# A change to a kernel

A Trainium2 kernel in raw Bass for eight cores. Each change is traced through the code before it is run; then its result is given, and at the end why.

## The inputs

From the reference program:

~~~python
kernel_name = 'mk_lm_tower_d1_tok_ids2048_r4_bf4629'
~~~

The reference program's inputs, by name, type and shape, before any split over the cores:

~~~text
x: int32 [16, 128]
L0_tok_E: float32 [32000, 128]
L0_tok_P: float32 [512, 128]
L0_attn_w_in: float32 [2560, 512]
L0_attn_w_out: float32 [512, 512]
L0_ffn_gate_W_packed: int32 [4096, 256]
L0_ffn_gate_scales: float32 [4096, 16]
L0_ffn_up_W_packed: int32 [4096, 256]
L0_ffn_up_scales: float32 [4096, 16]
L0_ffn_down_W_packed: int32 [512, 2048]
L0_ffn_down_scales: float32 [512, 128]
~~~

## The kernel

This version passes the check below.

~~~python
from contextlib import ExitStack
import concourse.bass as bass
from concourse import mybir
F32 = mybir.dt.float32
F16 = mybir.dt.float16
F8 = mybir.dt.float8e4
I32 = mybir.dt.int32
U32 = mybir.dt.uint32
U16 = mybir.dt.uint16
U8 = mybir.dt.uint8
ALU = mybir.AluOpType
ACT = mybir.ActivationFunctionType
AX_X = mybir.AxisListType.X
P = 128
CORES = 8
SEQS, SEQ_LEN = 16, 128
VOCAB, D_EMBED, D = 32000, 128, 512
MLP = 4096
HEAD_DIM, CHUNK = 32, 64
TT = SEQS // CORES
TOK = TT * SEQ_LEN
KT = D // P
CT = D // P
UNITS = 2
UC = CT // UNITS
UCP = UC * P
W = UC * TOK
Q, K, V, A, G = range(5)
RMS_EPS, LN_EPS = 1.1920928955078125e-07, 1e-05
A_LO, A_HI, PREFIX_LO = 0.6, 0.9995, 1e-06
GROUPS = 8
GW = MLP // GROUPS
MATS = 3
BLKS = 16
REP = P // BLKS
WORDS = 2 * GW
SLOTS = 4
PACKED_SLOTS = 3
STEPS = 2 * GROUPS
F_EXP, X_EXP, I_EXP = 12, 11, -11
CODE_UNIT = 64.0
PIECES = [(0, Q), (1, Q), (0, A), (0, K), (0, V), (1, A), (1, K), (1, V), (0, G), (1, G)]
PIECE_OF = {piece: i for i, piece in enumerate(PIECES)}
N_PIECES = len(PIECES)
WC_SLOTS = 5
FOLD_BANK, PIECE_BANK, PIECE_BANKS = 2, 4, 3
IOTA_BANK, PT_BANK, MEAN_BANK, EMB_BANK = 6, 5, 3, 4
RATE_BANK = SUM_BANK = WARM_BANK = 7
X2_BANK, GATE_BANK = 2, 4
WARM_FIRST, WARM_P = 6, 2
HEADS = P // HEAD_DIM
SUMS = UC * TT * HEADS
OUT_TILES = [(0, 0, D), (1, 0, D // 2), (1, D // 2, D // 2)]
FIRST_STEPS = 2
INTER_SLOTS, DOWN_LAG = 3, 2
def bank_of(i):
    return PIECE_BANK + i % PIECE_BANKS
class Steps:
    def __init__(self, eng, sem):
        self.eng, self.sem, self.n = eng, sem, 0
    def mark(self, instruction):
        instruction.then_inc(self.sem, 1)
        self.n += 1
        return self.n
    def wait(self, n):
        self.eng.wait_ge(self.sem, n)
    def run(self, instruction):
        self.wait(self.mark(instruction))
def lm_layer(nc, ids, table, p_rows, w_in, w_out, all_scales, packed, scale_parts, out):
    with ExitStack() as ctx:
        def sb(name, shape, dt):
            return ctx.enter_context(nc.sbuf_tensor(name, shape, dt))
        def sem(name):
            return ctx.enter_context(nc.semaphore(name))
        h = sb("h", [P, TT, D], F32)
        x2T = sb("x2T", [P, 2, KT, TOK], F16)
        xn2 = sb("xn2", [P, TT, 2, 2, P], F32)
        packed_sb = sb("packed_sb", [P, PACKED_SLOTS, MATS * WORDS], U8)
        codes = sb("codes", [P, 2, 2, MATS * WORDS], U8)
        sign = sb("sign", [P, MATS * WORDS], U8)
        scl = sb("scl", [P, 2, 2, MATS, GW], F16)
        wc = sb("wc", [P, WC_SLOTS, UCP], F32)
        w_out_sb = sb("w_out_sb", [P, CT, D], F32)
        w_elems = 2 * MATS * 2 * WORDS
        w0 = sb("w0", [P, w_elems], F16)
        w1 = sb("w1", [P, w_elems], F16)
        early = sb("early", [P, w_elems], F32)
        half = w_elems // 2
        slots = [t.rearrange("p (s m i w) -> p s m i w", s=2, m=MATS, i=2)
                 for t in (w0[:, :], w1[:, :], early[:, 0:half].bitcast(F16), early[:, half:].bitcast(F16))]
        at_p = N_PIECES * KT * UCP
        w_in_sb = early[:, 0:at_p].rearrange("p (j k c) -> p j k c", j=N_PIECES, k=KT)
        p_sb = early[:, at_p:at_p + D].rearrange("p (k e) -> p k e", k=KT)
        pc = early[:, at_p + D:at_p + 2 * D].rearrange("p (k e) -> p k e", k=KT)
        pt_sb = early[:, at_p + 2 * D:at_p + 3 * D]
        at_e = at_p + 3 * D
        emb = early[:, at_e:at_e + TT * P].rearrange("p (t e) -> p t e", t=TT)
        embs = early[:, at_e + TT * P:at_e + 2 * TT * P].rearrange("p (t e) -> p t e", t=TT)
        scales_sb = w1[:, 0:2 * MATS * GW].bitcast(F32).rearrange("p (m w) -> p m w", m=MATS)
        parts_sb = w1[:, 2 * MATS * GW:4 * MATS * GW].rearrange("p (s m w) -> p s m w", s=2, m=MATS)
        region = sb("region", [P, 8 * UNITS * W], F32)
        def unit_buffer(i):
            at = i * UNITS * W
            return region[:, at:at + UNITS * W].rearrange("p (u w) -> p u w", u=UNITS)
        tk, vs, sa, sg, qs, qr, mem, starts = (unit_buffer(i) for i in range(8))
        th = region[:, 0:2 * W].rearrange("p (b w) -> p b w", b=2)
        inter = region[:, 2 * W:(2 + INTER_SLOTS) * W].bitcast(F16)\
            .rearrange("p (b s w) -> p b s w", b=INTER_SLOTS, s=2)
        emb_t = sb("emb_t", [P, TOK], F32)
        embs_t = sb("embs_t", [P, TOK], F32)
        ident = sb("ident", [P, P], F32)
        iota = sb("iota", [P, P], F32)
        ones = sb("ones", [P, P], F32)
        mean = sb("mean", [P, P], F32)
        p_sum = sb("p_sum", [P, P], F32)
        head_mask = sb("head_mask", [P, HEADS], F32)
        rms = sb("rms", [P, UNITS, SUMS], F32)
        bias = sb("bias", [P, 4], F32)
        warm = sb("warm", [P, 4], F32)
        zeros = sb("zeros", [P, W], F16)
        ids_sb = sb("ids_sb", [P, TT], I32)
        ids_f = sb("ids_f", [P, 2, TT], F32)
        rows = sb("rows", [P, TT], I32)
        pmax = sb("pmax", [P, MATS], F32)
        gmax = sb("gmax", [P, MATS], F32)
        p2 = sb("p2", [P, MATS], F32)
        s_w = sb("s_w", [P, MATS], F32)
        s_up = sb("s_up", [P, MATS], F32)
        undo = sb("undo", [P, 4], F32)
        stats = sb("stats", [P, 2, TT, 6], F32)
        mv = sb("mv", [P, 2, TT, 2], F32)
        shift = sb("shift", [P, TT], F32)
        rstd = sb("rstd", [P, 2, TT], F32)
        ps = ctx.enter_context(nc.psum_tensor("ps", [P, 8, W], F32))
        ids_in, p_in, scales_in, w_out_in = sem("ids_in"), sem("p_in"), sem("scales_in"), sem("w_out_in")
        emb_in = [sem(f"emb_in{t}") for t in range(TT)]
        w_in_in = [sem(f"w_in_in{j}") for j in range(N_PIECES)]
        packed_in = [sem(f"packed_in{s}") for s in range(PACKED_SLOTS)]
        parts_stored, out_stored = sem("parts_stored"), sem("out_stored")
        scl_in = [sem(f"scl_in{s}") for s in range(2)]
        zeros_ready, ones_ready, iota_turned, ident_ready, mask_ready, rows_ready = (
            sem("zeros_ready"), sem("ones_ready"), sem("iota_turned"), sem("ident_ready"), sem("mask_ready"),
            sem("rows_ready"))
        p_summed, p_turned, pt_copied, mean_made, pc_ready = (
            sem("p_summed"), sem("p_turned"), sem("pt_copied"), sem("mean_made"), sem("pc_ready"))
        starts_zero, norm_ready, pool_zero, pmax_ready, gmax_ready, s_up_ready, scales_scaled, parts_ready, undo_ready = (
            sem("starts_zero"), sem("norm_ready"), sem("pool_zero"), sem("pmax_ready"), sem("gmax_ready"), sem("s_up_ready"), sem("scales_scaled"),
            sem("parts_ready"), sem("undo_ready"))
        emb_turned, emb_copied, h_made, var_ready, std_ready, embs_ready, embs_turned, embs_copied = (
            sem("emb_turned"), sem("emb_copied"), sem("h_made"), sem("var_ready"), sem("std_ready"),
            sem("embs_ready"), sem("embs_turned"), sem("embs_copied"))
        wc_made, wc_copied, piece_made = sem("wc_made"), sem("wc_copied"), sem("piece_made")
        q_squared, q_copied, sum_made, rms_ready, rms_inverted, rate_ready, rate_turned, q_normed = (
            sem("q_squared"), sem("q_copied"), sem("sum_made"), sem("rms_ready"), sem("rms_inverted"),
            sem("rate_ready"), sem("rate_turned"), sem("q_normed"))
        a_sig, k_tanh, v_copied, g_sig, y_ready = (
            sem("a_sig"), sem("k_tanh"), sem("v_copied"), sem("g_sig"), sem("y_ready"))
        attn_made, xn2_ready, x2_turned, x2_hi, x2_done, h_copied = (
            sem("attn_made"), sem("xn2_ready"), sem("x2_turned"), sem("x2_hi"), sem("x2_done"), sem("h_copied"))
        codes_ready, val_made, w_ready, step_used = (
            sem("codes_ready"), sem("val_made"), sem("w_ready"), sem("step_used"))
        gate_made, up_made, gelu_done, inter_ready, inter_hi, inter_done = (
            sem("gate_made"), sem("up_made"), sem("gelu_done"), sem("inter_ready"), sem("inter_hi"),
            sem("inter_done"))
        down_made, out_ready = sem("down_made"), sem("out_ready")
        dve_step = sem("dve_step")
        block = ctx.enter_context(nc.Block())
        def flat(ap):
            return ap.rearrange("p a b -> p (a b)")
        def turned(bank):
            return ps[:, bank, :].rearrange("p (k s) -> p k s", k=KT)
        def tile_tokens(t):
            return slice(t * SEQ_LEN, (t + 1) * SEQ_LEN)
        def unit_tokens(ap, t):
            return ap[:, t * UCP:(t + 1) * UCP]
        @block.sync
        def _(sp):
            def load_w_in(j):
                sp.dma_start(flat(w_in_sb[:, j]), w_in[j]).then_inc(w_in_in[j], 16)
            def load_packed(g):
                if g >= PACKED_SLOTS:
                    sp.wait_ge(codes_ready, g - PACKED_SLOTS + 1)
                sp.dma_start(packed_sb[:, g % PACKED_SLOTS, :], packed[g]).then_inc(packed_in[g % PACKED_SLOTS], 16)
            sp.dma_start(ids_sb[:, :], ids).then_inc(ids_in, 16)
            sp.dma_start(flat(p_sb), p_rows).then_inc(p_in, 16)
            load_w_in(0)
            sp.wait_ge(rows_ready, 1)
            load_w_in(1)
            sp.wait_ge(pool_zero, 1)
            sp.dma_start(flat(scales_sb), all_scales).then_inc(scales_in, 16)
            load_w_in(2)
            load_packed(0)
            load_w_in(3)
            load_packed(1)
            for j in range(4, N_PIECES):
                load_w_in(j)
            sp.dma_start(flat(w_out_sb), w_out).then_inc(w_out_in, 16)
            for g in range(2, GROUPS):
                load_packed(g)
            for i, (t, first, count) in enumerate(OUT_TILES):
                sp.wait_ge(out_ready, i + 1)
                sp.dma_start(out[t][:, first:first + count], h[:, t, first:first + count]).then_inc(out_stored, 16)
            sp.wait_ge(out_stored, 16 * len(OUT_TILES))
        @block.gpsimd
        def _(pool):
            def load_scales(g):
                src = scale_parts[g].unsqueeze(1).broadcast_to([BLKS, REP, 2 * MATS * GW])
                nc.gpsimd.dma_start(scl[:, g % 2].rearrange("p s m w -> p (s m w)"), src)\
                    .then_inc(scl_in[g % 2], 16)
            nc.gpsimd.memset(flat(starts), 0.0).then_inc(starts_zero, 1)
            pool.wait_ge(rows_ready, 1)
            for t in range(TT):
                nc.gpsimd.indirect_dma_start(
                    out=emb[:, t, :], out_offset=None, in_=table,
                    in_offset=bass.IndirectOffsetOnAxis(ap=rows[:, t:t + 1].bitcast(U32), axis=0),
                ).then_inc(emb_in[t], 16)
            nc.gpsimd.memset(gmax[:, :], 0.0).then_inc(pool_zero, 1)
            pool.wait_ge(pool_zero, 1)
            nc.gpsimd.partition_all_reduce(undo[:, 0:MATS], gmax[:, :], P,
                                           bass.bass_isa.ReduceOp.max).then_inc(pool_zero, 1)
            pool.wait_ge(pool_zero, 2)
            pool.wait_ge(pmax_ready, 1)
            nc.gpsimd.partition_all_reduce(gmax[:, :], pmax[:, :], P,
                                           bass.bass_isa.ReduceOp.max).then_inc(gmax_ready, 1)
            pool.wait_ge(parts_ready, 1)
            nc.gpsimd.dma_start(scale_parts.rearrange("g b w -> (g b) w"),
                                parts_sb.rearrange("p s m w -> p (s m w)")).then_inc(parts_stored, 16)
            pool.wait_ge(parts_stored, 16)
            load_scales(0)
            load_scales(1)
            for g in range(2, GROUPS):
                pool.wait_ge(w_ready, MATS * (g - 1))
                load_scales(g)
        @block.scalar
        def _(act):
            def convert(g, m):
                act.wait_ge(codes_ready, g + 1)
                if g == 1 and m == 0:
                    act.wait_ge(parts_stored, 16)
                if g == 2 and m == 0:
                    act.wait_ge(attn_made, TT)
                if g >= SLOTS and m == 0:
                    act.wait_ge(step_used, 2 * (g - SLOTS + 1))
                src = codes[:, g % 2].rearrange("p i (m w) -> p i m w", m=MATS)[:, :, m, :].bitcast(F8)
                nc.scalar.activation(slots[g % SLOTS][:, 1, m], src, ACT.Copy, scale=CODE_UNIT)\
                    .then_inc(val_made, 1)
            def piece(u, section):
                i = PIECE_OF[u, section]
                act.wait_ge(piece_made, i + 1)
                return ps[:, bank_of(i), :]
            def copy_emb(t):
                act.wait_ge(emb_turned, t + 1)
                nc.scalar.activation(emb_t[:, tile_tokens(t)], ps[:, EMB_BANK + t, 0:P], ACT.Copy)\
                    .then_inc(emb_copied, 1)
            def copy_embs(t):
                act.wait_ge(embs_turned, t + 1)
                nc.scalar.activation(embs_t[:, tile_tokens(t)], ps[:, EMB_BANK + t, 0:P], ACT.Copy)\
                    .then_inc(embs_copied, 1)
            def copy_wc(i):
                act.wait_ge(wc_made, i + 1)
                if i >= WC_SLOTS:
                    act.wait_ge(piece_made, i - WC_SLOTS + 1)
                nc.scalar.activation(wc[:, i % WC_SLOTS, :], ps[:, FOLD_BANK + i % 2, 0:UCP], ACT.Copy)\
                    .then_inc(wc_copied, 1)
            def first_std(t):
                act.wait_ge(var_ready, t + 1)
                nc.scalar.activation(rstd[:, 0, t:t + 1], mv[:, 0, t, 1:2], ACT.Sqrt, bias=bias[:, 1:2])\
                    .then_inc(std_ready, 1)
            def square(u):
                nc.scalar.activation(qr[:, u, :], piece(u, Q), ACT.Square).then_inc(q_squared, 1)
            def query(u):
                nc.scalar.activation(qs[:, u, :], piece(u, Q), ACT.Copy).then_inc(q_copied, 1)
            def rates(u):
                act.wait_ge(rms_inverted, 1)
                nc.scalar.activation(qr[:, u, :].rearrange("p (h e) -> p h e", e=HEAD_DIM),
                                     rms[:, u, :].unsqueeze(2).broadcast_to([P, SUMS, HEAD_DIM]), ACT.Copy)\
                    .then_inc(rate_ready, 1)
            def decay(u):
                nc.scalar.activation(sa[:, u, :], piece(u, A), ACT.Sigmoid, bias=bias[:, 0:1]).then_inc(a_sig, 1)
            def key(u):
                nc.scalar.activation(tk[:, u, :], piece(u, K), ACT.Tanh).then_inc(k_tanh, 1)
            def value(u):
                nc.scalar.activation(vs[:, u, :], piece(u, V), ACT.Copy).then_inc(v_copied, 1)
            def last_gate(t):
                act.wait_ge(piece_made, N_PIECES + t)
                src = ps[:, bank_of(N_PIECES - 1 + t), 0:UCP]
                nc.scalar.activation(unit_tokens(sg[:, 1, :], t), src, ACT.Sigmoid).then_inc(g_sig, 1)
            def second_std(t):
                act.wait_ge(var_ready, TT + t + 1)
                nc.scalar.activation(rstd[:, 1, t:t + 1], mv[:, 1, t, 1:2], ACT.Sqrt, bias=bias[:, 3:4],
                                     scale=2.0 ** (-2 * X_EXP)).then_inc(std_ready, 1)
            def second_norm(t):
                act.wait_ge(norm_ready, t + 1)
                for i in range(2):
                    src = ps[:, t, :].rearrange("p (b h r i) -> p i h b r", b=BLKS, h=2, i=2)[:, i]
                    dst = xn2[:, t, :, i, :].rearrange("p h (b r) -> p h b r", b=BLKS)
                    last = nc.scalar.activation(dst, src, ACT.Identity, bias=shift[:, t:t + 1],
                                                scale=rstd[:, 1, t:t + 1])
                last.then_inc(xn2_ready, 1)
            def x2_high(t):
                act.wait_ge(x2_turned, t + 1)
                nc.scalar.activation(x2T[:, 0, :, tile_tokens(t)], turned(X2_BANK + t), ACT.Copy).then_inc(x2_hi, 1)
            def copy_h(t):
                act.wait_ge(norm_ready, t + 1)
                nc.scalar.activation(h[:, t, :], ps[:, t, :], ACT.Copy).then_inc(h_copied, 1)
            def ffn_gelu(s):
                act.wait_ge(gate_made, s + 1)
                if s >= 2:
                    act.wait_ge(inter_done, s - 1)
                nc.scalar.activation(th[:, s % 2, :], ps[:, GATE_BANK + 2 * (s % 2), :], ACT.Gelu_apprx_tanh,
                                     scale=undo[:, 0:1]).then_inc(gelu_done, 1)
            def ffn_high(s):
                act.wait_ge(inter_ready, s + 1)
                if s >= INTER_SLOTS:
                    act.wait_ge(step_used, s - INTER_SLOTS + 1)
                nc.scalar.activation(inter[:, s % INTER_SLOTS, 0, :], th[:, s % 2, :], ACT.Copy).then_inc(inter_hi, 1)
            act.wait_ge(zeros_ready, 1)
            nc.scalar.activation(warm[:, 0:1], bias[:, 0:1], ACT.Sqrt)
            act.wait_ge(p_turned, 1)
            nc.scalar.activation(pt_sb, ps[:, PT_BANK, :], ACT.Copy).then_inc(pt_copied, 1)
            copy_wc(0)
            copy_emb(0)
            copy_emb(1)
            first_std(0)
            first_std(1)
            copy_wc(1)
            copy_embs(0)
            copy_embs(1)
            square(0)
            copy_wc(2)
            square(1)
            act.wait_ge(s_up_ready, 1)
            act.wait_ge(scales_in, 16)
            for m in range(MATS):
                nc.scalar.activation(parts_sb[:, 0, m, :], scales_sb[:, m, :], ACT.Copy, scale=s_up[:, m:m + 1])\
                    .then_inc(scales_scaled, 1)
            copy_wc(3)
            query(0)
            act.wait_ge(sum_made, UNITS)
            nc.scalar.activation(flat(rms[:, :, :]), ps[:, SUM_BANK, 0:UNITS * SUMS], ACT.Sqrt, bias=bias[:, 2:3],
                                 scale=1.0 / HEAD_DIM).then_inc(rms_ready, 1)
            query(1)
            copy_wc(4)
            nc.scalar.activation(warm[:, 1:2], bias[:, 0:1], ACT.Sigmoid)
            decay(0)
            rates(0)
            copy_wc(5)
            key(0)
            value(0)
            convert(0, 0)
            copy_wc(6)
            decay(1)
            rates(1)
            copy_wc(7)
            key(1)
            value(1)
            copy_wc(8)
            copy_wc(9)
            nc.scalar.activation(sg[:, 0, :], piece(0, G), ACT.Sigmoid).then_inc(g_sig, 1)
            for t in range(TT):
                last_gate(t)
            convert(0, 1)
            nc.scalar.activation(warm[:, 2:3], bias[:, 0:1], ACT.Sqrt)
            second_std(0)
            second_norm(0)
            x2_high(0)
            convert(0, 2)
            convert(1, 0)
            second_std(1)
            second_norm(1)
            x2_high(1)
            nc.scalar.activation(warm[:, 3:4], bias[:, 0:1], ACT.Gelu_apprx_tanh)
            for t in range(TT):
                copy_h(t)
            for s in range(STEPS):
                g = s // 2 + 1
                ffn_gelu(s)
                if s % 2 == 0 and g < GROUPS:
                    convert(g, 1)
                ffn_high(s)
                if s % 2 == 0 and g < GROUPS:
                    convert(g, 2)
                if s % 2 == 1 and g + 1 < GROUPS:
                    convert(g + 1, 0)
        @block.tensor
        def _(pe):
            def keep_warm(n):
                for _ in range(n):
                    nc.tensor.matmul(ps[:, WARM_BANK, :], zeros[:, 0:P], zeros[:, :], start=True, stop=True)
            def turn_emb(t):
                pe.wait_ge(emb_in[t], 16)
                nc.tensor.transpose(ps[:, EMB_BANK + t, 0:P], emb[:, t, :], ident[:, :]).then_inc(emb_turned, 1)
            def make_h(t):
                pe.wait_ge(emb_copied, t + 1)
                nc.tensor.matmul(ps[:, t, :], emb_t[:, tile_tokens(t)], pt_sb, start=True, stop=True)\
                    .then_inc(h_made, 1)
            def open_sum(t):
                pe.wait_ge(var_ready, t + 1)
                nc.tensor.matmul(ps[:, t, :], emb_t[:, tile_tokens(t)], pt_sb, start=True, stop=False)
            def turn_embs(t):
                pe.wait_ge(embs_ready, t + 1)
                nc.tensor.transpose(ps[:, EMB_BANK + t, 0:P], embs[:, t, :], ident[:, :]).then_inc(embs_turned, 1)
            def fold(i):
                pe.wait_ge(w_in_in[i], 16)
                if i >= 2:
                    pe.wait_ge(wc_copied, i - 1)
                for kt in range(KT):
                    last = nc.tensor.matmul(ps[:, FOLD_BANK + i % 2, 0:UCP], pc[:, kt, :], w_in_sb[:, i, kt, :],
                                            start=(kt == 0), stop=(kt == KT - 1))
                last.then_inc(wc_made, 1)
            def make_piece(i):
                pe.wait_ge(wc_copied, i + 1)
                for c in range(UC):
                    dst = ps[:, bank_of(i), :].rearrange("p (t c s) -> p c t s", t=TT, c=UC)[:, c]
                    last = nc.tensor.matmul(dst, wc[:, i % WC_SLOTS, c * P:(c + 1) * P],
                                            embs_t[:, :].rearrange("p (t s) -> p t s", t=TT), start=True, stop=True)
                last.then_inc(piece_made, 1)
            def make_last_piece(t):
                i = N_PIECES - 1
                for c in range(UC):
                    last = nc.tensor.matmul(ps[:, bank_of(i + t), c * P:(c + 1) * P],
                                            wc[:, i % WC_SLOTS, c * P:(c + 1) * P], embs_t[:, tile_tokens(t)],
                                            start=True, stop=True)
                last.then_inc(piece_made, 1)
            def sum_squares(u):
                pe.wait_ge(q_squared, u + 1)
                for ct in range(UC * TT):
                    at = u * SUMS + ct * HEADS
                    last = nc.tensor.matmul(ps[:, SUM_BANK, at:at + HEADS],
                                            qr[:, u, ct * P:(ct + 1) * P], head_mask[:, :], start=True, stop=True)
                last.then_inc(sum_made, 1)
            def turn_rates(u):
                pe.wait_ge(rate_ready, u + 1)
                if u:
                    pe.wait_ge(q_normed, u)
                for ct in range(UC * TT):
                    last = nc.tensor.transpose(ps[:, RATE_BANK, ct * P:(ct + 1) * P], qr[:, u, ct * P:(ct + 1) * P],
                                               ident[:, :])
                last.then_inc(rate_turned, 1)
            def project(u, t):
                for c in range(UC):
                    cc = UC * u + c
                    last = nc.tensor.matmul(ps[:, t, :], sg[:, u, (t * UC + c) * P:(t * UC + c + 1) * P],
                                            w_out_sb[:, cc, :], start=False, stop=(cc == CT - 1))
                return last
            def turn_x2(t):
                pe.wait_ge(xn2_ready, t + 1)
                for kt in range(KT):
                    nib, hf = kt // 2, kt % 2
                    last = nc.tensor.transpose(turned(X2_BANK + t)[:, kt, :], xn2[:, t, hf, nib, :], ident[:, :])
                last.then_inc(x2_turned, 1)
            def gate_up(s, first, count, m):
                g, nh, b = s // 2, s % 2, s % 2
                w = slots[g % SLOTS]
                terms = [(ws, xs, kt) for ws, xs in ((0, 0), (1, 0), (0, 1)) for kt in range(KT)]
                for i in range(2):
                    n = (2 * nh + i) * P
                    for j, (ws, xs, kt) in enumerate(terms):
                        if s == 0 and xs == 1 and kt == 0:
                            pe.wait_ge(x2_done, first // SEQ_LEN + 1)
                        at = (kt % 2) * GW + n
                        last = nc.tensor.matmul(
                            ps[:, GATE_BANK + 2 * b + m, i * TOK + first:i * TOK + first + count],
                            w[:, ws, m, kt // 2, at:at + P], x2T[:, xs, kt, first:first + count],
                            start=(j == 0), stop=(j == len(terms) - 1))
                return last
            def gate_up_step(s):
                for m, made in ((0, gate_made), (1, up_made)):
                    pe.wait_ge(w_ready, MATS * (s // 2) + m + 1)
                    if s >= 2 and m == 0:
                        pe.wait_ge(inter_ready, s - 1)
                    gate_up(s, 0, TOK, m).then_inc(made, 1)
            def down(s):
                g, nh, b = s // 2, s % 2, s % INTER_SLOTS
                w = slots[g % SLOTS]
                pe.wait_ge(inter_done, s + 1)
                if s == 0:
                    pe.wait_ge(h_copied, TT)
                if nh == 0:
                    pe.wait_ge(w_ready, MATS * (g + 1))
                for bank, (t, first, count) in enumerate(OUT_TILES):
                    for i in range(2):
                        for j, (xs, ws) in enumerate(((0, 0), (0, 1), (1, 0))):
                            at, col = i * TOK + t * P, nh * D + first
                            last = nc.tensor.matmul(ps[:, bank, 0:count], inter[:, b, xs, at:at + P],
                                                    w[:, ws, 2, i, col:col + count],
                                                    start=(s == 0 and i == 0 and j == 0),
                                                    stop=(s == STEPS - 1 and i == 1 and j == 2))
                    if s == STEPS - 1:
                        last.then_inc(down_made, 1)
                if s < STEPS - 1:
                    last.then_inc(step_used, 1)
            pe.wait_ge(ones_ready, 1)
            nc.tensor.matmul(ps[:, IOTA_BANK, 0:P], iota[0:1, :], ones[0:1, :], start=True, stop=True)\
                .then_inc(iota_turned, 1)
            pe.wait_ge(zeros_ready, 1)
            keep_warm(WARM_FIRST)
            pe.wait_ge(ident_ready, 1)
            pe.wait_ge(p_in, 16)
            for kt in range(KT):
                last = nc.tensor.transpose(ps[:, PT_BANK, kt * P:(kt + 1) * P], p_sb[:, kt, :], ident[:, :])
            last.then_inc(p_turned, 1)
            pe.wait_ge(p_summed, 1)
            nc.tensor.matmul(ps[:, MEAN_BANK, 0:P], mean[:, :], p_sum[:, :], start=True, stop=True)\
                .then_inc(mean_made, 1)
            keep_warm(WARM_P)
            pe.wait_ge(pc_ready, 1)
            fold(0)
            turn_emb(0)
            pe.wait_ge(pt_copied, 1)
            turn_emb(1)
            make_h(0)
            make_h(1)
            fold(1)
            turn_embs(0)
            turn_embs(1)
            fold(2)
            pe.wait_ge(embs_copied, TT)
            make_piece(0)
            make_piece(1)
            fold(3)
            pe.wait_ge(mask_ready, 1)
            sum_squares(0)
            make_piece(2)
            sum_squares(1)
            fold(4)
            fold(5)
            pe.wait_ge(q_copied, 1)
            make_piece(3)
            pe.wait_ge(q_copied, 2)
            make_piece(4)
            fold(6)
            turn_rates(0)
            pe.wait_ge(a_sig, 1)
            make_piece(5)
            fold(7)
            pe.wait_ge(k_tanh, 1)
            make_piece(6)
            pe.wait_ge(v_copied, 1)
            make_piece(7)
            turn_rates(1)
            fold(8)
            fold(9)
            pe.wait_ge(a_sig, 2)
            make_piece(8)
            pe.wait_ge(k_tanh, 2)
            pe.wait_ge(wc_copied, N_PIECES)
            make_last_piece(0)
            pe.wait_ge(v_copied, 2)
            make_last_piece(1)
            for t in range(TT):
                open_sum(t)
            pe.wait_ge(w_out_in, 16)
            pe.wait_ge(y_ready, 1)
            project(0, 0)
            pe.wait_ge(y_ready, 2)
            project(1, 0).then_inc(attn_made, 1)
            project(0, 1)
            turn_x2(0)
            pe.wait_ge(y_ready, 3)
            project(1, 1).then_inc(attn_made, 1)
            pe.wait_ge(x2_hi, 1)
            for m in range(2):
                pe.wait_ge(w_ready, m + 1)
                for s in range(FIRST_STEPS):
                    if m == 1 and s == FIRST_STEPS - 1:
                        turn_x2(1)
                    gate_up(s, 0, SEQ_LEN, m)
            pe.wait_ge(x2_hi, TT)
            for s in range(FIRST_STEPS):
                gate_up(s, SEQ_LEN, SEQ_LEN, 0).then_inc(gate_made, 1)
                gate_up(s, SEQ_LEN, SEQ_LEN, 1).then_inc(up_made, 1)
            for s in range(FIRST_STEPS, STEPS):
                gate_up_step(s)
                if s >= DOWN_LAG:
                    down(s - DOWN_LAG)
            for s in range(STEPS - DOWN_LAG, STEPS):
                down(s)
        @block.vector
        def _(dve):
            own = Steps(dve, dve_step)
            V_ = nc.vector
            at = {}
            def unpack_shift(g):
                if g >= 2:
                    dve.wait_ge(val_made, MATS * (g - 1))
                dve.wait_ge(packed_in[g % PACKED_SLOTS], 16 * (g // PACKED_SLOTS + 1))
                word = packed_sb[:, g % PACKED_SLOTS, :].bitcast(U32)
                low, high = (codes[:, g % 2, i, :].bitcast(U32) for i in range(2))
                at["high", g] = own.mark(V_.tensor_scalar(high, word, 2, 0x1C1C1C1C, ALU.logical_shift_right,
                                                          ALU.bitwise_and))
                own.mark(V_.tensor_scalar(low, word, 2, 0x1C1C1C1C, ALU.logical_shift_left, ALU.bitwise_and))
                at["sign", g] = own.mark(V_.tensor_scalar(sign[:, :].bitcast(U32), word, 4, 0x80808080,
                                                          ALU.logical_shift_left, ALU.bitwise_and))
            def unpack_join(g):
                word = packed_sb[:, g % PACKED_SLOTS, :].bitcast(U32)
                low, high = (codes[:, g % 2, i, :].bitcast(U32) for i in range(2))
                own.wait(at["high", g])
                V_.scalar_tensor_tensor(high, word, 0x80808080, high, ALU.bitwise_and, ALU.bitwise_or)
                own.wait(at["sign", g])
                V_.tensor_tensor(low, low, sign[:, :].bitcast(U32), ALU.bitwise_or).then_inc(codes_ready, 1)
            def unpack(g):
                unpack_shift(g)
                unpack_join(g)
            def by_half(ap):
                return ap.rearrange("p i (h w) -> p (i h) w", h=2)
            def scale_high(g, m):
                if m == 0:
                    dve.wait_ge(scl_in[g % 2], 16 * (g // 2 + 1))
                dve.wait_ge(val_made, MATS * g + m + 1)
                V_.tensor_tensor(by_half(slots[g % SLOTS][:, 0, m]), by_half(slots[g % SLOTS][:, 1, m]),
                                 scl[:, g % 2, 0, m, :].unsqueeze(1).broadcast_to([P, 4, GW]), ALU.mult)
            def scale_low(g, m):
                low = by_half(slots[g % SLOTS][:, 1, m])
                V_.tensor_tensor(low, low, scl[:, g % 2, 1, m, :].unsqueeze(1).broadcast_to([P, 4, GW]), ALU.mult)\
                    .then_inc(w_ready, 1)
            def scale_codes(g, m):
                scale_high(g, m)
                scale_low(g, m)
            def scale_factors():
                dve.wait_ge(gmax_ready, 1)
                own.run(V_.tensor_scalar(p2[:, :], gmax[:, :], 1e-30, None, ALU.max))
                bits = p2[:, :].bitcast(U32)
                own.run(V_.tensor_scalar(bits, bits, 0x7F800000, None, ALU.bitwise_and))
                own.run(V_.reciprocal(s_w[:, :], p2[:, :]))
                own.run(V_.tensor_scalar(s_w[:, :], s_w[:, :], 2.0 ** F_EXP, None, ALU.mult))
                V_.tensor_scalar(s_up[:, :], s_w[:, :], 1.0 + 2.0 ** -9, None, ALU.mult).then_inc(s_up_ready, 1)
            def scales_high():
                dve.wait_ge(scales_scaled, MATS)
                top = flat(parts_sb[:, 0]).bitcast(U16)
                at["scales"] = own.mark(V_.tensor_scalar(top, top, 0xFFFC, None, ALU.bitwise_and))
            def scales_low():
                own.wait(at["scales"])
                for m in range(MATS):
                    last = V_.scalar_tensor_tensor(parts_sb[:, 1, m, :], scales_sb[:, m, :], s_w[:, m:m + 1],
                                                   parts_sb[:, 0, m, :], ALU.mult, ALU.subtract)
                last.then_inc(parts_ready, 1)
            def undo_factors():
                dve.wait_ge(pool_zero, 2)
                own.mark(V_.tensor_scalar(undo[:, 0:1], p2[:, 0:1], 2.0 ** -(F_EXP + X_EXP), None, ALU.mult))
                own.mark(V_.tensor_scalar(undo[:, 1:2], s_w[:, 0:1], 2.0 ** (I_EXP - 2 * F_EXP - X_EXP), None,
                                          ALU.mult))
                own.run(V_.scalar_tensor_tensor(undo[:, 2:3], p2[:, 0:1], 2.0 ** (-I_EXP - F_EXP), p2[:, 1:2],
                                                ALU.mult, ALU.mult))
                V_.tensor_tensor(undo[:, 3:4], undo[:, 2:3], p2[:, 2:3], ALU.mult).then_inc(undo_ready, 1)
            def first_stats(t):
                dve.wait_ge(h_made, t + 1)
                own.run(V_.bn_stats(stats[:, 0, t, :], ps[:, t, :]))
                V_.bn_aggr(mv[:, 0, t, :], stats[:, 0, t, :]).then_inc(var_ready, 1)
            def scale_emb(t):
                dve.wait_ge(std_ready, t + 1)
                own.run(V_.reciprocal(rstd[:, 0, t:t + 1], rstd[:, 0, t:t + 1]))
                V_.tensor_scalar(embs[:, t, :], emb[:, t, :], rstd[:, 0, t:t + 1], None, ALU.mult)\
                    .then_inc(embs_ready, 1)
            def norm_q(u):
                dve.wait_ge(q_copied, u + 1)
                dve.wait_ge(rate_turned, u + 1)
                V_.tensor_tensor(qs[:, u, :], qs[:, u, :], ps[:, RATE_BANK, :], ALU.mult).then_inc(q_normed, 1)
            def copy_starts(u):
                dve.wait_ge(a_sig, u + 1)
                dve.wait_ge(starts_zero, 1)
                at["starts", u] = own.mark(V_.tensor_scalar(starts[:, u, ::CHUNK], sa[:, u, ::CHUNK], A_LO, A_HI,
                                                            ALU.max, ALU.min))
            def clamp_decay(u):
                own.wait(at["starts", u])
                at["decay", u] = own.mark(V_.tensor_scalar(sa[:, u, :], sa[:, u, :], A_LO, A_HI, ALU.max, ALU.min))
            def start_sequences(u):
                own.wait(at["decay", u])
                at["decay", u] = own.mark(V_.memset(sa[:, u, ::SEQ_LEN], 0.0))
            def scan_prefix(u):
                own.wait(at["decay", u])
                at["prefix", u] = own.mark(V_.tensor_tensor_scan(mem[:, u, :], sa[:, u, :], starts[:, u, :], 0.0,
                                                                 ALU.mult, ALU.max))
            def prefix(u):
                copy_starts(u)
                clamp_decay(u)
                start_sequences(u)
                scan_prefix(u)
            def key_value(u, part):
                keys = part(tk[:, u, :])
                dve.wait_ge(k_tanh, u + 1)
                dve.wait_ge(v_copied, u + 1)
                at["kv", u, part] = own.mark(V_.tensor_tensor(keys, keys, part(vs[:, u, :]), ALU.mult))
            def weigh_key_value(u, part):
                keys = part(tk[:, u, :])
                own.wait(at["prefix", u])
                own.wait(at["kv", u, part])
                at["kv", u, part] = own.mark(V_.scalar_tensor_tensor(keys, part(mem[:, u, :]), PREFIX_LO, keys,
                                                                     ALU.min, ALU.mult))
            def scan_memory(u, part):
                own.wait(at["kv", u, part])
                at["mem", u, part] = own.mark(V_.tensor_tensor_scan(part(mem[:, u, :]), part(sa[:, u, :]),
                                                                    part(tk[:, u, :]), 0.0, ALU.mult, ALU.add))
            def query_memory(u, part):
                memory = part(mem[:, u, :])
                own.wait(at["mem", u, part])
                dve.wait_ge(q_normed, u + 1)
                at["qm", u, part] = own.mark(V_.scalar_tensor_tensor(memory, memory, 1.0 / PREFIX_LO,
                                                                     part(qs[:, u, :]), ALU.mult, ALU.mult))
            def less_value(u, part):
                memory = part(mem[:, u, :])
                own.wait(at["qm", u, part])
                at["y", u, part] = own.mark(V_.tensor_tensor(memory, memory, part(vs[:, u, :]), ALU.subtract))
            def gate_memory(u, part, n):
                gate = part(sg[:, u, :])
                dve.wait_ge(g_sig, n)
                own.wait(at["y", u, part])
                at["g", u, part] = own.mark(V_.tensor_tensor(gate, gate, part(mem[:, u, :]), ALU.mult))
            def add_value(u, part):
                gate, v = part(sg[:, u, :]), part(vs[:, u, :])
                own.wait(at["g", u, part])
                V_.tensor_tensor(gate, gate, v, ALU.add).then_inc(y_ready, 1)
            def whole(ap):
                return ap
            def first_tile(ap):
                return unit_tokens(ap, 0)
            def second_tile(ap):
                return unit_tokens(ap, 1)
            def second_stats(t):
                dve.wait_ge(attn_made, t + 1)
                at["stats", t] = own.mark(V_.bn_stats(stats[:, 1, t, :], ps[:, t, :]))
            def second_variance(t):
                own.wait(at["stats", t])
                V_.bn_aggr(mv[:, 1, t, :], stats[:, 1, t, :]).then_inc(var_ready, 1)
            def norm_factors(t):
                dve.wait_ge(var_ready, TT + t + 1)
                dve.wait_ge(std_ready, TT + t + 1)
                own.run(V_.reciprocal(rstd[:, 1, t:t + 1], rstd[:, 1, t:t + 1]))
                V_.scalar_tensor_tensor(shift[:, t:t + 1], mv[:, 1, t, 0:1], -1.0, rstd[:, 1, t:t + 1],
                                        ALU.mult, ALU.mult).then_inc(norm_ready, 1)
            def x2_low(t):
                dve.wait_ge(x2_hi, t + 1)
                V_.tensor_tensor(x2T[:, 1, :, tile_tokens(t)], turned(X2_BANK + t), x2T[:, 0, :, tile_tokens(t)],
                                 ALU.subtract).then_inc(x2_done, 1)
            def ffn_up(s):
                dve.wait_ge(gelu_done, s + 1)
                dve.wait_ge(up_made, s + 1)
                b = s % 2
                V_.scalar_tensor_tensor(th[:, b, :], th[:, b, :], undo[:, 1:2], ps[:, GATE_BANK + 2 * b + 1, :],
                                        ALU.mult, ALU.mult).then_inc(inter_ready, 1)
            def ffn_low(s):
                dve.wait_ge(inter_hi, s + 1)
                i = s % INTER_SLOTS
                V_.tensor_tensor(inter[:, i, 1, :], th[:, s % 2, :], inter[:, i, 0, :], ALU.subtract)\
                    .then_inc(inter_done, 1)
            at["ones"] = own.mark(V_.memset(ones[:, :], 1.0))
            for i, value in enumerate((2.0, LN_EPS, RMS_EPS, LN_EPS * 2.0 ** (-2 * X_EXP))):
                V_.memset(bias[:, i:i + 1], value)
            own.wait(at["ones"])
            at["iota"] = own.mark(V_.tensor_tensor_scan(iota[:, :], ones[:, :], ones[:, :], 0.0, ALU.mult, ALU.add))
            own.wait(at["iota"])
            V_.memset(mean[:, :], 1.0 / D).then_inc(ones_ready, 1)
            V_.memset(zeros[:, :], 0.0).then_inc(zeros_ready, 1)
            dve.wait_ge(iota_turned, 1)
            own.run(V_.tensor_tensor(ident[:, :], iota[:, :], ps[:, IOTA_BANK, 0:P], ALU.is_equal))
            dve.wait_ge(ids_in, 16)
            own.run(V_.tensor_scalar(ids_f[:, 0, :], ids_sb[:, :], 0.0, float(VOCAB), ALU.is_lt, ALU.mult))
            own.run(V_.tensor_tensor(ids_f[:, 1, :], ids_f[:, 0, :], ids_sb[:, :], ALU.add))
            V_.tensor_scalar(rows[:, :], ids_f[:, 1, :], 0.0, float(VOCAB - 1), ALU.max, ALU.min)\
                .then_inc(rows_ready, 1)
            V_.tensor_reduce(head_mask[:, :], ident[:, :].rearrange("p (h e) -> p h e", e=HEAD_DIM), AX_X,
                             ALU.add).then_inc(mask_ready, 1)
            dve.wait_ge(mask_ready, 1)
            V_.memset(warm[:, 3:4], 0.0).then_inc(ident_ready, 1)
            dve.wait_ge(p_in, 16)
            V_.tensor_reduce(p_sum[:, :], p_sb.rearrange("p k e -> p e k"), AX_X, ALU.add).then_inc(p_summed, 1)
            dve.wait_ge(mean_made, 1)
            V_.tensor_tensor(pc, p_sb, ps[:, MEAN_BANK, 0:P].unsqueeze(1).broadcast_to([P, KT, P]), ALU.subtract)\
                .then_inc(pc_ready, 1)
            first_stats(0)
            first_stats(1)
            scale_emb(0)
            scale_emb(1)
            dve.wait_ge(scales_in, 16)
            V_.tensor_reduce(pmax[:, :], scales_sb, AX_X, ALU.max, apply_absolute_value=True).then_inc(pmax_ready, 1)
            unpack_shift(0)
            scale_factors()
            unpack_join(0)
            undo_factors()
            scales_high()
            scales_low()
            unpack_shift(1)
            dve.wait_ge(rms_ready, 1)
            V_.reciprocal(flat(rms[:, :, :]), flat(rms[:, :, :])).then_inc(rms_inverted, 1)
            unpack_join(1)
            prefix(0)
            norm_q(0)
            key_value(0, whole)
            weigh_key_value(0, whole)
            prefix(1)
            scan_memory(0, whole)
            query_memory(0, whole)
            less_value(0, whole)
            key_value(1, first_tile)
            weigh_key_value(1, first_tile)
            norm_q(1)
            scan_memory(1, first_tile)
            query_memory(1, first_tile)
            gate_memory(0, whole, 1)
            less_value(1, first_tile)
            add_value(0, whole)
            gate_memory(1, first_tile, 2)
            add_value(1, first_tile)
            key_value(1, second_tile)
            weigh_key_value(1, second_tile)
            scan_memory(1, second_tile)
            query_memory(1, second_tile)
            second_stats(0)
            second_variance(0)
            less_value(1, second_tile)
            norm_factors(0)
            gate_memory(1, second_tile, 3)
            add_value(1, second_tile)
            scale_high(0, 0)
            scale_low(0, 0)
            x2_low(0)
            scale_high(0, 1)
            second_stats(1)
            second_variance(1)
            scale_low(0, 1)
            norm_factors(1)
            scale_high(0, 2)
            x2_low(1)
            scale_low(0, 2)
            dve.wait_ge(undo_ready, 1)
            for s in range(STEPS):
                g = s // 2 + 1
                if s % 2 == 0 and g < GROUPS:
                    scale_codes(g, 0)
                if s % 2 == 1 and g + 1 < GROUPS:
                    unpack(g + 1)
                ffn_up(s)
                if g < GROUPS:
                    scale_codes(g, 1 + s % 2)
                ffn_low(s)
            for bank, (t, first, count) in enumerate(OUT_TILES):
                dve.wait_ge(down_made, bank + 1)
                columns = h[:, t, first:first + count]
                V_.scalar_tensor_tensor(columns, ps[:, bank, 0:count], undo[:, 3:4], columns, ALU.mult, ALU.add)\
                    .then_inc(out_ready, 1)
def kernel(x, L0_tok_E, L0_tok_P, L0_attn_w_in, L0_attn_w_out, L0_ffn_gate_W_packed, L0_ffn_gate_scales,
           L0_ffn_up_W_packed, L0_ffn_up_scales, L0_ffn_down_W_packed, L0_ffn_down_scales):
    import numpy as np
    import concourse.bacc as bacc
    from concourse.bass_utils import run_bass_kernel_spmd
    def array(a):
        return np.asarray(a)
    def hidden_columns(a):
        a = a.reshape((GROUPS, BLKS, 2, REP, 2) + a.shape[1:])
        return np.moveaxis(a, (2, 4, 1, 3), (-4, -3, -2, -1)).reshape((GROUPS,) + a.shape[5:] + (GW,))
    def words(a):
        return np.swapaxes(a.reshape(a.shape[:-1] + (BLKS, 2, REP)), -3, -2).reshape(a.shape[:-1] + (2, P))
    def codes(w):
        return array(w).astype(np.uint8)
    def up_words(w):
        w = hidden_columns(words(codes(w)))
        return w.transpose(0, 2, 1, 3).reshape(GROUPS, P, WORDS)
    def up_scales(s):
        return hidden_columns(array(s))
    def down_words(w):
        w = words(codes(w).reshape(D, GROUPS, GW // 2))
        return w.transpose(1, 3, 2, 0).reshape(GROUPS, P, WORDS)
    def down_scales(s):
        return array(s).reshape(D, GROUPS, BLKS).transpose(1, 2, 0)
    w_in = array(L0_attn_w_in).reshape(5, UNITS, UCP, KT, P)
    shared = {
        "table": array(L0_tok_E),
        "p_rows": array(L0_tok_P).reshape(KT, P, D_EMBED).transpose(1, 0, 2).reshape(P, KT * D_EMBED),
        "w_in": np.stack([w_in[section, u].transpose(2, 1, 0).reshape(P, KT * UCP)
                          for u, section in PIECES]),
        "w_out": array(L0_attn_w_out).T.reshape(CT, P, D).transpose(1, 0, 2).reshape(P, CT * D),
        "all_scales": np.stack([a.reshape(P, GW) for a in (
            up_scales(L0_ffn_gate_scales), up_scales(L0_ffn_up_scales), down_scales(L0_ffn_down_scales))],
            axis=1).reshape(P, MATS * GW),
        "packed": np.stack([up_words(L0_ffn_gate_W_packed), up_words(L0_ffn_up_W_packed),
                            down_words(L0_ffn_down_W_packed)], axis=2).reshape(GROUPS, P, MATS * WORDS),
    }
    shared = {k: np.ascontiguousarray(v) for k, v in shared.items()}
    ids = array(x).reshape(CORES, TT, SEQ_LEN)
    in_maps = [{"ids": np.ascontiguousarray(ids[core].T), **shared} for core in range(CORES)]
    nc = bacc.Bacc("TRN2", target_bir_lowering=False, num_devices=CORES)
    aps = [nc.dram_tensor(k, v.shape, mybir.dt.from_np(v.dtype), kind="ExternalInput").ap()
           for k, v in in_maps[0].items()]
    scale_parts = nc.dram_tensor("scale_parts", (GROUPS, BLKS, 2 * MATS * GW), F16, kind="Internal").ap()
    out = nc.dram_tensor("out", (TT, SEQ_LEN, D), F32, kind="ExternalOutput").ap()
    lm_layer(nc, *aps, scale_parts, out)
    result = run_bass_kernel_spmd(nc, in_maps, core_ids=list(range(CORES)))
    return np.concatenate([result.results[core]["out"] for core in range(CORES)], axis=0)
~~~

## The check

Each version is built for the chip and then run in the instruction-level simulator with its race detector on. The run must end, and the outputs must be finite and agree with the reference within bounds. A version can fail by a data race, a semaphore race, a deadlock, NaN or inf, wrong values, a read of memory that it has not written, or a refusal by the build. The simulator fills memory that was never written with NaN and refuses most reads of bytes that still belong to an earlier tile.

## Change 1, to the kernel above

~~~diff
--- before.py
+++ after.py
@@ -44,7 +44,10 @@
 N_PIECES = len(PIECES)
 WC_SLOTS = 5
 FOLD_BANK, PIECE_BANK, PIECE_BANKS = 2, 4, 3
-IOTA_BANK, PT_BANK, MEAN_BANK, EMB_BANK = 6, 5, 3, 4
+IOTA_BANK = LAST_BANK = 6
+SPARE_AT, LAST_AT = P, 2 * P
+SPARE_FIRST = 100
+PT_BANK, MEAN_BANK, EMB_BANK = 5, 3, 4
 RATE_BANK = SUM_BANK = WARM_BANK = 7
 X2_BANK, GATE_BANK = 2, 4
 WARM_FIRST, WARM_P = 6, 2
@@ -121,6 +124,8 @@
         ids_sb = sb("ids_sb", [P, TT], I32)
         ids_f = sb("ids_f", [P, 2, TT], F32)
         rows = sb("rows", [P, TT], I32)
+        past = sb("past", [P, TT], F32)
+        last_row = sb("last_row", [1, P], F32)
         pmax = sb("pmax", [P, MATS], F32)
         gmax = sb("gmax", [P, MATS], F32)
         p2 = sb("p2", [P, MATS], F32)
@@ -133,6 +138,7 @@
         rstd = sb("rstd", [P, 2, TT], F32)
         ps = ctx.enter_context(nc.psum_tensor("ps", [P, 8, W], F32))
         ids_in, p_in, scales_in, w_out_in = sem("ids_in"), sem("p_in"), sem("scales_in"), sem("w_out_in")
+        last_in, last_spread, emb_ready = sem("last_in"), sem("last_spread"), sem("emb_ready")
         emb_in = [sem(f"emb_in{t}") for t in range(TT)]
         w_in_in = [sem(f"w_in_in{j}") for j in range(N_PIECES)]
         packed_in = [sem(f"packed_in{s}") for s in range(PACKED_SLOTS)]
@@ -314,6 +320,7 @@
                 if s >= INTER_SLOTS:
                     act.wait_ge(step_used, s - INTER_SLOTS + 1)
                 nc.scalar.activation(inter[:, s % INTER_SLOTS, 0, :], th[:, s % 2, :], ACT.Copy).then_inc(inter_hi, 1)
+            nc.scalar.dma_start(last_row[:, :], table[VOCAB - 1:VOCAB, :]).then_inc(last_in, 16)
             act.wait_ge(zeros_ready, 1)
             nc.scalar.activation(warm[:, 0:1], bias[:, 0:1], ACT.Sqrt)
             act.wait_ge(p_turned, 1)
@@ -388,7 +395,7 @@
                 for _ in range(n):
                     nc.tensor.matmul(ps[:, WARM_BANK, :], zeros[:, 0:P], zeros[:, :], start=True, stop=True)
             def turn_emb(t):
-                pe.wait_ge(emb_in[t], 16)
+                pe.wait_ge(emb_ready, t + 1)
                 nc.tensor.transpose(ps[:, EMB_BANK + t, 0:P], emb[:, t, :], ident[:, :]).then_inc(emb_turned, 1)
             def make_h(t):
                 pe.wait_ge(emb_copied, t + 1)
@@ -493,8 +500,13 @@
             pe.wait_ge(ones_ready, 1)
             nc.tensor.matmul(ps[:, IOTA_BANK, 0:P], iota[0:1, :], ones[0:1, :], start=True, stop=True)\
                 .then_inc(iota_turned, 1)
+            nc.tensor.matmul(ps[:, IOTA_BANK, SPARE_AT:SPARE_AT + TT], iota[0:1, :],
+                             iota[0:1, SPARE_FIRST:SPARE_FIRST + TT], start=True, stop=True).then_inc(iota_turned, 1)
             pe.wait_ge(zeros_ready, 1)
             keep_warm(WARM_FIRST)
+            pe.wait_ge(last_in, 16)
+            nc.tensor.matmul(ps[:, LAST_BANK, LAST_AT:LAST_AT + P], ones[0:1, :], last_row[:, :],
+                             start=True, stop=True).then_inc(last_spread, 1)
             pe.wait_ge(ident_ready, 1)
             pe.wait_ge(p_in, 16)
             for kt in range(KT):
@@ -643,6 +655,11 @@
                 own.run(V_.scalar_tensor_tensor(undo[:, 2:3], p2[:, 0:1], 2.0 ** (-I_EXP - F_EXP), p2[:, 1:2],
                                                 ALU.mult, ALU.mult))
                 V_.tensor_tensor(undo[:, 3:4], undo[:, 2:3], p2[:, 2:3], ALU.mult).then_inc(undo_ready, 1)
+            def take_last_row(t):
+                dve.wait_ge(emb_in[t], 16)
+                dve.wait_ge(last_spread, 1)
+                V_.copy_predicated(emb[:, t, :], past[:, t:t + 1].bitcast(U32).broadcast_to([P, P]),
+                                   ps[:, LAST_BANK, LAST_AT:LAST_AT + P]).then_inc(emb_ready, 1)
             def first_stats(t):
                 dve.wait_ge(h_made, t + 1)
                 own.run(V_.bn_stats(stats[:, 0, t, :], ps[:, t, :]))
@@ -650,6 +667,7 @@
             def scale_emb(t):
                 dve.wait_ge(std_ready, t + 1)
                 own.run(V_.reciprocal(rstd[:, 0, t:t + 1], rstd[:, 0, t:t + 1]))
+                dve.wait_ge(emb_ready, t + 1)
                 V_.tensor_scalar(embs[:, t, :], emb[:, t, :], rstd[:, 0, t:t + 1], None, ALU.mult)\
                     .then_inc(embs_ready, 1)
             def norm_q(u):
@@ -756,8 +774,11 @@
             dve.wait_ge(ids_in, 16)
             own.run(V_.tensor_scalar(ids_f[:, 0, :], ids_sb[:, :], 0.0, float(VOCAB), ALU.is_lt, ALU.mult))
             own.run(V_.tensor_tensor(ids_f[:, 1, :], ids_f[:, 0, :], ids_sb[:, :], ALU.add))
-            V_.tensor_scalar(rows[:, :], ids_f[:, 1, :], 0.0, float(VOCAB - 1), ALU.max, ALU.min)\
-                .then_inc(rows_ready, 1)
+            own.run(V_.tensor_scalar(past[:, :], ids_f[:, 1, :], float(VOCAB - 1), None, ALU.is_gt))
+            dve.wait_ge(iota_turned, 2)
+            own.run(V_.copy_predicated(ids_f[:, 1, :], past[:, :].bitcast(U32),
+                                       ps[:, IOTA_BANK, SPARE_AT:SPARE_AT + TT]))
+            V_.tensor_scalar(rows[:, :], ids_f[:, 1, :], 0.0, None, ALU.max).then_inc(rows_ready, 1)
             V_.tensor_reduce(head_mask[:, :], ident[:, :].rearrange("p (h e) -> p h e", e=HEAD_DIM), AX_X,
                              ALU.add).then_inc(mask_ready, 1)
             dve.wait_ge(mask_ready, 1)
@@ -767,6 +788,8 @@
             dve.wait_ge(mean_made, 1)
             V_.tensor_tensor(pc, p_sb, ps[:, MEAN_BANK, 0:P].unsqueeze(1).broadcast_to([P, KT, P]), ALU.subtract)\
                 .then_inc(pc_ready, 1)
+            take_last_row(0)
+            take_last_row(1)
             first_stats(0)
             first_stats(1)
             scale_emb(0)
~~~

### Trace

1. The hunks, in order.
 - Constants: `IOTA_BANK = LAST_BANK = 6`, `SPARE_AT, LAST_AT = 128, 256`, `SPARE_FIRST = 100`. The other bank numbers are unchanged.
 - SBUF: `past` [128,2] F32 and `last_row` [1,128] F32. Semaphores: `last_in`, `last_spread`, `emb_ready`.
 - ACT: its first instruction is now a DMA of `table[31999:32000, :]` into `last_row`.
 - PE: `turn_emb` waits on `emb_ready`. A second matmul goes to bank 6 columns 128..129 and increments `iota_turned`. A third goes to bank 6 columns 256..383 and increments `last_spread`.
 - DVE: `past`, a `copy_predicated` into `ids_f`, and `rows` without the upper clamp. `take_last_row(0)` and `take_last_row(1)` come before `first_stats`, and `scale_emb` gains a wait.

2. Space. The existing tiles add up to about 199604 bytes per partition. The new ones add 512 + 8. The usable size is about 208 KiB = 212992, so this is not near the limit.

3. Row selection. Is every gathered row still in range? The second matmul gives `iota[p] * iota[100+t]` = (p+1)·(101+t), from 101 up to 128·102 = 13056, below 32000. An id of 32000 or more has `past` = 1.0, so `ids_f` takes a spare row. A negative id gets 32000 added, then `ALU.max` with 0. An id of exactly 31999 is not greater than 31999 and keeps its row. The indices are in bounds.

4. Final embedding values. `take_last_row(t)` overwrites rows where `past` is nonzero with `ones.T @ last_row`, which is row 31999 on each partition. The old code clamped such ids to 31999, so the meaning is the same. Bits of 1.0 seen as U32 are nonzero and 0.0 is zero, so the mask is sound.

5. Operand legality. Each `copy_predicated` has one SBUF mask and one PSUM data operand, and VectorE may take one tensor input from PSUM. All start at partition 0. The mask broadcast `[P, 1]` to `[P, P]` matches `emb[:, t, :]`. The matmul with K = 1 has the form of the existing iota matmul. Output widths of 2 and 128 fp32 at columns 128 and 256 lie within one 512-column bank. Nothing illegal appears.

6. First writers. `past` is written by `own.run`, so its completion is awaited before either use. `last_row` is written by the ACT DMA, and PE does `pe.wait_ge(last_in, 16)`. `iota` and `ones` are covered by `ones_ready`. `emb` is covered by `dve.wait_ge(emb_in[t], 16)`, and PE's transpose by `emb_ready`. `scale_emb` waits `emb_ready` before its read on the same engine.

7. Can the new waits close a cycle? `last_spread` needs `last_in`, which needs only ACT's first instruction, and `zeros_ready`, which DVE gives before it waits `iota_turned`. `take_last_row(0)` follows `pc_ready` on DVE and needs the gather, which needs `rows_ready`, already given. PE does `fold(0)` after `pc_ready`, then waits `emb_ready` 1. `first_stats` comes after both takes. No cycle is found.

8. `iota_turned` semantics. Both increments come from PE matmuls, which complete in program order. The wait for 1 is met by the first and the wait for 2 by the second. No ambiguity arises there.

9. Bank 6 between PE and DVE. PE issues, with nothing between them, the iota matmul to `ps[:, 6, 0:128]` (`iota_turned` becomes 1) and the spare matmul to `ps[:, 6, 128:130]` (becomes 2). DVE does `dve.wait_ge(iota_turned, 1)` and then `V_.tensor_tensor(ident, iota, ps[:, IOTA_BANK, 0:P], ALU.is_equal)`. Does anything order the spare matmul against this read? PE has no wait before it beyond `ones_ready`, which DVE raised earlier. DVE does not wait for 2 until after the ids steps. The read and the write are therefore unordered. The columns are disjoint, but the Trainium skill's PSUM page says a collision is by bank × 32-partition quadrant, not by address. It lists a TensorE write with a VectorE read at disjoint columns as a measured collision. Both cover all four quadrants of bank 6.

10. The third matmul. After `keep_warm(6)` PE waits `last_in` 16 and writes bank 6 columns 256..383. On DVE, the `is_equal` read and then `own.run(V_.copy_predicated(ids_f[:, 1, :], ..., ps[:, 6, 128:130]))` lie between `iota_turned` and `rows_ready`. Does PE wait for either? `pe.wait_ge(ident_ready, 1)` stands after the third matmul, not before it. `zeros_ready` is raised before both DVE reads. `last_in` comes from a DMA on ACT's queue, which depends on neither. So this write also has no edge with the two DVE reads of bank 6. On timing, the ids DMA and the last-row DMA both start at the kernel's beginning, so the copy and the matmul can fall close together.

11. Later uses of bank 6. `make_piece(2)` writes bank 4 + 2 = 6. It follows `embs_copied` 2, hence `embs_ready` 2, hence both `take_last_row` reads on DVE. That order holds. The reads by `take_last_row` follow `last_spread`, the last early write to bank 6. Those are ordered as well.

12. Can the first-matmul flag on later writes hurt data? `start=True` clears the written-bits of bank 6 only, not its data, and no group accumulates there. The values in columns 0..127 survive.

13. Weighing. Arithmetic, bounds, operands, space and deadlock close. What remains are the PE writes to bank 6 without any order against DVE reads of bank 6: the spare matmul against `is_equal`, and the `last_spread` matmul against `is_equal` and the ids `copy_predicated`. The missing order exists on every schedule; the overlap in time depends on the schedule. The first met is the spare matmul against the `is_equal` read. The forecast is a PSUM bank conflict reported as a data race. Some chance of a pass remains if a check only compares addresses or the accesses happen not to overlap.

Verdict before the run: it fails with a data race (chance of passing: 14 in 100).

### Result

The version failed with a data race.

~~~text
PsumBankConflict: PSUM bank conflict (core 0): DVE READ(ps) and the earlier PE WRITE(ps) both use PSUM bank 6, partitions 0-31, and nothing orders them: the earlier instruction is PE instruction #2 and engine DVE is only synchronized with PE instructions through #1.
Prior Instruction I-372 :  PE Matmult out=[dt.float32@ps_set+3200:[[4096, 128], [1, 2]]] in=[dt.float32@iota_set+100:[[128, 1], [1, 2]], dt.float32@iota_set:[[128, 1], [1, 128]]] start_tensor_calc=True stop_tensor_calc=True tile_size=(32, 128) tile_position=(0, 0)  update:S[iota_turned]++1
Current Instruction I-1797 : DVE TensorTensor wait:S[iota_turned]>=1 out=[dt.float32@ident_set:[[128, 128], [1, 128]]] in=[dt.float32@iota_set:[[128, 128], [1, 128]], dt.float32@ps_set+3072:[[4096, 128], [1, 128]]] op=AluOpType.is_equal  update:S[dve_step]++1
~~~

## Trying a fix

Step 9 found it: PE #2 (I-372) writes `ps_set+3200`, DVE I-1797 reads `ps_set+3072`, both bank 6, with only `iota_turned` 1 awaited. Step 10 found the same slip in the `last_spread` matmul. The read must await 2, and the third matmul must follow `ident_ready`.

~~~diff
--- before.py
+++ after.py
@@ -505,8 +505,8 @@
             pe.wait_ge(zeros_ready, 1)
             keep_warm(WARM_FIRST)
+            pe.wait_ge(ident_ready, 1)
             pe.wait_ge(last_in, 16)
             nc.tensor.matmul(ps[:, LAST_BANK, LAST_AT:LAST_AT + P], ones[0:1, :], last_row[:, :],
                              start=True, stop=True).then_inc(last_spread, 1)
-            pe.wait_ge(ident_ready, 1)
             pe.wait_ge(p_in, 16)
             for kt in range(KT):
@@ -770,5 +770,5 @@
             V_.memset(mean[:, :], 1.0 / D).then_inc(ones_ready, 1)
             V_.memset(zeros[:, :], 0.0).then_inc(zeros_ready, 1)
-            dve.wait_ge(iota_turned, 1)
+            dve.wait_ge(iota_turned, 2)
             own.run(V_.tensor_tensor(ident[:, :], iota[:, :], ps[:, IOTA_BANK, 0:P], ALU.is_equal))
             dve.wait_ge(ids_in, 16)
~~~

Both early matmuls now precede `is_equal`. DVE raises `ident_ready` only after both `own.run` reads of bank 6, so the third matmul follows them. `make_piece(2)` already follows `take_last_row` through `emb_ready`. No cycle appears, since `ident_ready` needs neither `last_in` nor `last_spread`, and no space is added. The remaining risk is a hidden fault in the new predicated copies. Chance of passing: 90 in 100.

The patched version passed the check.

The pass confirms the two order changes together; neither hunk was run alone, and the patched version was not run on a chip. The patch cures the fault and keeps the whole change. The overlap of `is_equal` with the spare matmul, which it rules out, is the reported fault itself. It also holds the `last_spread` matmul until `ident_ready`, which covers both DVE reads of bank 6 and also the `head_mask` reduction and a memset that do not touch that bank. "The read must await 2" and "the third matmul must follow `ident_ready`" are too strong: separate free banks would also serve. No other place needs mending.

## Why change 1 failed

The deciding rule comes from the Trainium skill's page on PSUM: accesses by two engines to one bank and 32-partition quadrant need an order, even at disjoint columns. Before the change, the iota matmul was the only write to bank 6 at that stage, so DVE's wait for 1 covered it. By the same page, an actual overlap on the chip raises `PSUM_COLLISION` and can give the reader wrong data.

The trace in hindsight. Step 9 decided it: it named the very pair in the message.

One clause is too wide: step 12's "no group accumulates there" holds only at that early stage, since `gate_up` later accumulates in bank 6 (`GATE_BANK + 2 * b + m` with `b` = 1 and `m` = 0). That does not touch the fault. The recounts hold: 199604 bytes, a largest spare index of 128·102 = 13056, and `make_piece(2)` in bank 4 + 2 = 6.

Step 10's second fault stands in the printed code of the failing version but was not reported. The patched version lacks it, because the `last_spread` matmul comes after `ident_ready`. Step 13's doubt about a check that "only compares addresses" was a guess; the message settles it, since the check goes by bank.

To carry over. When a matmul is added to a PSUM bank and 32-partition quadrant that another engine already reads, check that the reader's wait counts the new write too, or that the write waits for the read; disjoint columns do not separate them.
